# A change to a kernel

A Trainium2 kernel in Tile for eight cores. Each change is traced through the code before it is run; then its result is given, and at the end why.

## The inputs

From the reference program:

~~~python
kernel_name = 'mk_metaformer_d1_conv_nchw96_r2_35d614'
~~~

The reference program's inputs, by name, type and shape, before any split over the cores:

~~~text
x: bfloat16 [4, 48, 128, 128]
L0_conv_w_pc: bfloat16 [12, 12, 3, 3]
L0_conv_w_in: bfloat16 [254, 48, 1, 1]
L0_conv_fft_w: bfloat16 [254, 1, 1, 8, 5]
L0_conv_w_out: bfloat16 [48, 127, 1, 1]
L0_ffn_W1: bfloat16 [192, 48]
L0_ffn_b1: bfloat16 [192]
L0_ffn_W2: bfloat16 [48, 192]
L0_ffn_b2: bfloat16 [48]
~~~

## The kernel

This version passes the check below.

~~~python
import numpy as np
import concourse.bass as bass
from concourse import mybir
from concourse.libnrt import PhysicalAddress, logical_to_physical_core_id
from concourse.replica_groups import get_dma_mask_from_physical
ACT = mybir.ActivationFunctionType
ALU = mybir.AluOpType
AX = mybir.AxisListType
F32, F16, BF16, U16 = mybir.dt.float32, mybir.dt.float16, mybir.dt.bfloat16, mybir.dt.uint16
NODE = 128
MAGIC = float(2**31)
GS = 16.0
def input_shard_spec():
    return {"x": (("core_a", "core_b"), None, None, None)}
def _basis():
    n = np.arange(8)
    B, idx, seen = [], [], set()
    for k1 in range(8):
        for k2 in range(8):
            if (k1, k2) in seen:
                continue
            m = ((-k1) % 8, (-k2) % 8)
            seen |= {(k1, k2), m}
            ph = 2 * np.pi * (k1 * n[:, None] + k2 * n[None, :]) / 8
            kk = (k1, k2) if k2 <= 4 else m
            c, s = np.cos(ph).ravel(), np.sin(ph).ravel()
            B.append(c / np.linalg.norm(c))
            idx.append(kk)
            if m != (k1, k2):
                B.append(s / np.linalg.norm(s))
                idx.append(kk)
    return np.array(B), idx
def _constants():
    B, idx = _basis()
    F = np.zeros((8, 2, 8, 2, 64))
    for p in range(2):
        F[:, p, :, p, :] = B.T.reshape(8, 8, 64)
    F = F.reshape(128, 128)
    G = F.T * GS
    sel = np.zeros((128, 128))
    for f, (a, b) in enumerate(idx):
        for p in range(2):
            if b in (0, 4):
                sel[a * 5 + b, p * 64 + f] += 0.5 / GS
                sel[((-a) % 8) * 5 + b, p * 64 + f] += 0.5 / GS
            else:
                sel[a * 5 + b, p * 64 + f] += 1.0 / GS
    C = 48 * np.eye(48) - 1
    Cm = np.zeros((128, 96))
    Cm[0:48, 0:48] = C
    Cm[64:112, 48:96] = C
    msk = np.zeros((128, 8))
    ex = np.zeros((128, 128))
    for e in range(2):
        for k in range(48):
            msk[e * 64 + k, e * 4 + k // 12] = 1
            ex[k % 12, e * 64 + k] = 1
    return np.concatenate([Cm, np.eye(128), ex, msk, F, G, sel], axis=1).astype(np.float16)
def kernel(tc, ins, outs):
    nc = tc.nc
    x, out = ins["x"], outs[0]
    V, S, P, T = nc.vector, nc.scalar, nc.gpsimd, nc.tensor
    cdata = _constants()
    cdram = nc.inline_tensor(cdata, name="kconst")
    mk = np.zeros((2, 128, 2), np.float32)
    mk[1, 112:, 0] = 1.0
    mk[0, :16, 1] = 1.0
    mdram = nc.inline_tensor(mk, name="kmask")
    zdram = nc.inline_tensor(np.zeros((16, 2048), np.float32), name="kzero")
    with (
        tc.sbuf_pool(name="persist", bufs=1) as pp,
        tc.sbuf_pool(name="work", bufs=2) as wp,
        tc.psum_pool(name="ps", bufs=1) as ps,
    ):
        def bank(tag="m"):
            return ps.tile([128, 512], F32, name=tag, tag=tag, bufs={"z": 2, "ab": 3, "d": 1, "m": 2}[tag])
        def after(later, earlier):
            tc.add_manual_dep(later.ins, earlier.ins.name,
                              mybir.DependencyInfo(mybir.DependencyClass.NoSync, mybir.DependencyReason.DATA),
                              reason="accumulation groups of one bank in turn")
        pid = nc.sync.partition_id()
        half = nc.sync.snap(pid % 2)
        xr = pp.tile([128, 4, 8, 8, 16], BF16, name="xr")
        xs = pp.tile([128, 4, 8, 8, 16], BF16, name="xs")
        xh = pp.tile([48, 8, 8, 16], BF16, name="xh")
        masks = pp.tile([128, 2], F32, name="masks")
        cs = pp.tile([128, cdata.shape[1]], F16, name="cs")
        V.memset(xh[:], 0.0)
        NC1 = 96 + 128 + 128 + 8
        nc.scalar.dma_start(out=cs[:, 0:NC1], in_=cdram[:, 0:NC1])
        for p in (48, 112):
            nc.scalar.dma_start(out=xr[p:p + 16].rearrange("p q r w c -> p (q r w c)").bitcast(F32), in_=zdram[:, :])
        xv = x[0, :, bass.ds(half * 64, 64), :].rearrange("c (q s r) w -> c q s (r w)", q=4, s=2)
        for q0, q1 in ((0, 1), (1, 2), (2, 4)):
            for s in range(2):
                nc.sync.dma_start(out=xr[s * 64:s * 64 + 48, q0:q1].rearrange("p q r w c -> p q (r w c)"),
                                  in_=xv[:, q0:q1, s])
        for r in (0, 7):
            nc.sync.dma_start(out=xh[:, :, r, :],
                              in_=x[0, :, bass.ds(64 - half, 1), :].rearrange("c r (w k) -> c (r w) k", k=16))
        nc.sync.dma_start(out=masks[:], in_=mdram[bass.ds(half, 1), :, :].rearrange("o p k -> (o p) k"))
        Cm, I, Ex, Msk = cs[:, 0:96], cs[:, 96:224], cs[:, 224:352], cs[:, 352:360]
        Fm, Gm, Sel = cs[:, 360:488], cs[:, 488:616], cs[:, 616:744]
        wi = pp.tile([128, 2, 48], BF16, name="wi")
        fw = pp.tile([128, 2, 40], BF16, name="fw")
        wo = pp.tile([48, 128], BF16, name="wo")
        w1a = pp.tile([128, 48], BF16, name="w1a")
        w1c = pp.tile([64, 48], BF16, name="w1c")
        w2 = pp.tile([48, 192], BF16, name="w2")
        wpc = pp.tile([12, 12, 9], BF16, name="wpc")
        b1r = pp.tile([1, 192], BF16, name="b1r")
        b2r = pp.tile([1, 48], BF16, name="b2r")
        P.memset(wo[:, 96:128], 0.0)
        w_in, fft, w_out = ins["L0_conv_w_in"], ins["L0_conv_fft_w"], ins["L0_conv_w_out"]
        W1, b1, W2, b2 = ins["L0_ffn_W1"], ins["L0_ffn_b1"], ins["L0_ffn_W2"], ins["L0_ffn_b2"]
        w_in2 = w_in[:, :, :, :].rearrange("o c a b -> o (c a b)")
        fft2 = fft[:, :, :, :, :].rearrange("o a b r c -> o (a b r c)")
        nc.scalar.dma_start(out=wpc[:], in_=ins["L0_conv_w_pc"][:, :, :, :].rearrange("o i a b -> o i (a b)"))
        nc.scalar.dma_start(out=cs[:, NC1:], in_=cdram[:, NC1:])
        for h in range(2):
            nc.gpsimd.dma_start(out=wi[:, h, :], in_=w_in2[126 * h:126 * h + 128, :])
            nc.gpsimd.dma_start(out=fw[:, h, :], in_=fft2[126 * h:126 * h + 128, :])
        nc.scalar.dma_start(out=wo[:, 0:127], in_=w_out[:, :, :, :].rearrange("o c a b -> o (c a b)"))
        nc.scalar.dma_start(out=w1a[:], in_=W1[0:128, :])
        nc.scalar.dma_start(out=w1c[:], in_=W1[128:192, :])
        nc.scalar.dma_start(out=w2[:], in_=W2[:, :])
        nc.scalar.dma_start(out=b1r[:], in_=b1[:].rearrange("(o p) -> o p", o=1))
        nc.scalar.dma_start(out=b2r[:], in_=b2[:].rearrange("(o p) -> o p", o=1))
        def quant(dst, src):
            V.tensor_scalar(out=dst.bitcast(U16), in0=src.bitcast(U16), scalar1=MAGIC, scalar2=MAGIC,
                            op0=ALU.add, op1=ALU.subtract)
        xt = pp.tile([128, 4, 8, 2, 64], F16, name="xt")
        xt12 = pp.tile([128, 960], F16, name="xt12")
        P.memset(xt[:, :, :, :, 48:64], 0.0)
        x12 = xt12[:].rearrange("p (w g c) -> p w g c", w=8, g=10)
        ss = pp.tile([128, 80], F32, name="ss1")
        rst = pp.tile([128, 80], F32, name="rst1")
        neghalf = pp.tile([128, 16], F32, name="neghalf")
        eps1 = pp.tile([128, 1], F32, name="eps1")
        dummy = pp.tile([128, 2], F32, name="dummy")
        V.memset(eps1[:], 2304.0e-6)
        V.memset(neghalf[:], -0.5)
        S.activation(out=dummy[:, 0:1], in_=eps1[:], func=ACT.Sqrt)
        def rstd1(k):
            S.activation(out=rst[:, k], in_=ss[:, k], func=ACT.Sqrt, bias=eps1[:], scale=1.0 / 48)
            V.reciprocal(out=rst[:, k], in_=rst[:, k])
        def ln1(q):
            V.tensor_copy(out=xs[:, q].rearrange("p w r c -> p r w c"), in_=xr[:, q])
            dps = []
            for w0 in (0, 4):
                dp = bank()
                dps.append(dp)
                for j in range(4):
                    T.matmul(dp[:, j * 96:(j + 1) * 96], lhsT=xs[:, q, w0 + j].rearrange("p r c -> p (r c)"), rhs=Cm,
                             start=True, stop=True)
                k0 = q * 16 + w0 * 2
                sq = wp.tile([128, 384], F32, name="sq", bufs=4)
                S.activation(out=sq[:], in_=dp[:, 0:384], func=ACT.Square)
                V.tensor_reduce(out=ss[:, k0:k0 + 8], in_=sq[:].rearrange("p (k c) -> p k c", c=48), axis=AX.X, op=ALU.add)
            rstd1(slice(q * 16, q * 16 + 16))
            for w0, dp in zip((0, 4), dps):
                k0 = q * 16 + w0 * 2
                d4 = dp[:, 0:384].rearrange("p (w s c) -> p w s c", w=4, s=2)
                r4 = rst[:, k0:k0 + 8].rearrange("p (w s) -> p w s", s=2).unsqueeze(3)
                V.tensor_tensor(out=x12[:, w0:w0 + 4, 1 + 2 * q:3 + 2 * q, :], in0=d4[:, :, :, 0:12],
                                in1=r4.to_broadcast([128, 4, 2, 12]), op=ALU.mult)
                V.tensor_tensor(out=xt[:, q, w0:w0 + 4, :, 12:48], in0=d4[:, :, :, 12:48],
                                in1=r4.to_broadcast([128, 4, 2, 36]), op=ALU.mult)
        def ln1_halo():
            xhp = bank()
            for w in range(8):
                T.matmul(xhp[:, w * 48:(w + 1) * 48], lhsT=xh[:, w].rearrange("p r c -> p (r c)"), rhs=Cm[0:48, 0:48],
                         start=True, stop=True)
            sq = wp.tile([128, 384], F32, name="sq", bufs=4)
            S.activation(out=sq[:], in_=xhp[:, 0:384], func=ACT.Square)
            V.tensor_reduce(out=ss[:, 64:72], in_=sq[:].rearrange("p (w c) -> p w c", w=8), axis=AX.X, op=ALU.add)
            rstd1(slice(64, 72))
            for e in range(2):
                rm = pp.tile([128, 8], F32, name=f"rm{e}")
                V.tensor_scalar(out=rm[:], in0=rst[:, 64:72], scalar1=masks[:, e:e + 1], scalar2=None, op0=ALU.mult)
                V.tensor_tensor(out=x12[:, :, 9 * e, :],
                                in0=xhp[:, 0:384].rearrange("p (w c) -> p w c", w=8)[:, :, 0:12],
                                in1=rm[:].unsqueeze(2).to_broadcast([128, 8, 12]), op=ALU.mult)
        wblk = pp.tile([128, 9, 2, 64], F16, name="wblk")
        P.memset(wblk[:], 0.0)
        w12 = pp.tile([12, 9, 12], F16, name="w12")
        def conv_weights():
            wa = bank()
            for t in range(9):
                T.matmul(wa[0:12, t * 12:(t + 1) * 12], lhsT=wpc[:, :, t], rhs=I[0:12, 0:12], start=True, stop=True)
            V.tensor_copy(out=w12[:].rearrange("p t o -> p (t o)"), in_=wa[0:12, 0:108])
            wb = bank()
            T.matmul(wb[:, 0:108], lhsT=Ex[0:12, :], rhs=w12[:].rearrange("p t o -> p (t o)"), start=True, stop=True)
            for e in range(2):
                V.tensor_tensor(
                    out=wblk[:, :, e, 0:48].rearrange("p t (g o) -> p t g o", g=4),
                    in0=wb[:, 0:108].rearrange("p (t o) -> p t o", o=12).unsqueeze(2).to_broadcast([128, 9, 4, 12]),
                    in1=Msk[:, e * 4:e * 4 + 4].unsqueeze(1).unsqueeze(3).to_broadcast([128, 9, 4, 12]), op=ALU.mult)
        XPs, cvs = [], []
        for h in range(2):
            XPs.append(pp.tile([128, 6, 130], F16, name=f"XP{h}"))
            cvs.append(pp.tile([128, 8, 64], F16, name=f"cv{h}"))
            P.memset(XPs[h][:], 0.0)
        def conv(h):
            XP, cv = XPs[h], cvs[h]
            for w0 in (0, 4):
                tp = bank()
                prev = None
                for j in range(4):
                    b = (w0 + j) * 120 + (1 + 4 * h) * 12
                    for e in range(2):
                        rows = slice(e * 64, e * 64 + 48)
                        c0 = j * 96
                        own = (16, 96, 0, 80) if e == 0 else (0, 80, 48, 128)
                        halo = (0, 16, -12, 112, 128) if e == 0 else (80, 96, 12, 0, 16)
                        m = T.matmul(tp[rows, c0 + own[0]:c0 + own[1]], lhsT=xt12[:, b:b + 48],
                                     rhs=I[:, own[2]:own[3]], start=True, stop=True)
                        T.matmul(tp[rows, c0 + halo[0]:c0 + halo[1]], lhsT=xt12[:, b + halo[2]:b + halo[2] + 48],
                                 rhs=I[:, halo[3]:halo[4]], start=True, stop=True)
                for e in range(2):
                    rows = slice(e * 64, e * 64 + 48)
                    S.copy(out=XP[rows, :, 1 + w0 * 16:65 + w0 * 16].rearrange("p r (w c) -> p w r c", c=16),
                           in_=tp[rows, 0:384].rearrange("p (w r c) -> p w r c", w=4, r=6))
            cp = bank()
            for t in range(9):
                dy, dx = t // 3, t % 3
                T.matmul(cp[:], lhsT=wblk[:, t].rearrange("p e c -> p (e c)"),
                         rhs=XP[:, dy:dy + 4, dx:dx + 128], start=t == 0, stop=t == 8)
            S.copy(out=cv[:].rearrange("p w (r c) -> p r w c", r=4),
                   in_=cp[:].rearrange("p (r w c) -> p r w c", r=4, w=8))
            tb = bank()
            for w in range(8):
                for e in range(2):
                    T.matmul(tb[e * 64:e * 64 + 64, w * 48:w * 48 + 48], lhsT=cv[:, w], rhs=I[:, e * 64:e * 64 + 48],
                             start=True, stop=True)
            for k in range(2):
                S.copy(out=xt[:, 2 * h + k, :, :, 0:12],
                       in_=tb[:, 0:384].rearrange("p (w k s c) -> p k w s c", w=8, k=2, s=2)[:, k])
        WinT = pp.tile([128, 2, 2, 128], F16, name="WinT")
        fwT = pp.tile([40, 2, 128], F16, name="fwT")
        Wf = pp.tile([128, 256], F32, name="Wf")
        woT = pp.tile([128, 2, 128], F16, name="woT")
        cwT = pp.tile([128, 48], F16, name="cwT")
        w1r = pp.tile([128, 3, 128], F16, name="w1r")
        W1T = pp.tile([128, 3, 128], F16, name="W1T")
        w2r = pp.tile([128, 3, 128], F16, name="w2r")
        W2T = pp.tile([128, 3, 128], F16, name="W2T")
        bq = pp.tile([128, 3], F32, name="bq")
        b16 = pp.tile([128, 3], F16, name="b16")
        for t in (WinT, woT, w1r, w2r, fwT, b16):
            P.memset(t[:], 0.0)
        def weights_a():
            wps = bank()
            for d in range(2):
                r = slice(d * 64, d * 64 + 48)
                for h in range(2):
                    T.matmul(wps[r, h * 128:h * 128 + 127], lhsT=wi[:, h, :], rhs=I[:, h:h + 127], start=True, stop=True)
                V.tensor_copy(out=WinT[r, d, :, 0:127],
                              in_=wps[r, 0:256].rearrange("p (h c) -> p h c", h=2)[:, :, 0:127])
            fps = bank()
            for h in range(2):
                T.matmul(fps[0:40, h * 128:h * 128 + 127], lhsT=fw[:, h, :], rhs=I[:, h:h + 127], start=True, stop=True)
            V.tensor_copy(out=fwT[:, :, 0:127], in_=fps[0:40, 0:256].rearrange("p (h c) -> p h c", h=2)[:, :, 0:127])
            fps2 = bank()
            T.matmul(fps2[:, 0:256], lhsT=Sel[0:40, :], rhs=fwT[:].rearrange("p h c -> p (h c)"), start=True, stop=True)
            V.tensor_copy(out=Wf[:], in_=fps2[:, 0:256])
        def weights_b():
            wps = bank()
            T.matmul(wps[:, 0:48], lhsT=wo[:, :], rhs=I[0:48, 0:48], start=True, stop=True)
            T.matmul(wps[:, 64:112], lhsT=wo[:, :], rhs=Cm[0:48, 0:48], start=True, stop=True)
            S.mul(out=woT[:, 0, 0:48], in_=wps[:, 0:48], mul=GS)
            S.mul(out=woT[:, 1, 64:112], in_=wps[:, 0:48], mul=GS)
            S.mul(out=cwT[:], in_=wps[:, 64:112], mul=GS)
            w1p, w2p, bp = bank(), bank(), bank()
            T.matmul(w2p[:, 0:48], lhsT=w2[:, 0:128], rhs=I[0:48, 0:48], start=True, stop=True)
            T.matmul(bp[:, 0:1], lhsT=b1r[:, 0:128], rhs=I[0:1, 0:1], start=True, stop=True)
            for d in range(2):
                r, rf = slice(d * 64, d * 64 + 48), slice(d * 64, d * 64 + 64)
                T.matmul(w1p[r, 0:128], lhsT=w1a[:], rhs=I, start=True, stop=True)
                T.matmul(w1p[r, 128:192], lhsT=w1c[:], rhs=I[0:64, 0:64], start=True, stop=True)
                S.copy(out=w1r[r, d, :], in_=w1p[r, 0:128])
                S.copy(out=w1r[r, 2, d * 64:d * 64 + 64], in_=w1p[r, 128:192])
                T.matmul(w2p[rf, 64:112], lhsT=w2[:, 128:192], rhs=I[0:48, 0:48], start=True, stop=True)
                S.copy(out=w2r[:, d, d * 64:d * 64 + 48], in_=w2p[:, 0:48])
                S.copy(out=w2r[rf, 2, d * 64:d * 64 + 48], in_=w2p[rf, 64:112])
                T.matmul(bp[rf, 1:2], lhsT=b1r[:, 128:192], rhs=I[0:1, 0:1], start=True, stop=True)
                T.matmul(bp[r, 2:3], lhsT=b2r[:, :], rhs=I[0:1, 0:1], start=True, stop=True)
                S.copy(out=b16[r, 2:3], in_=bp[r, 2:3])
            S.copy(out=b16[:, 0:2], in_=bp[:, 0:2])
            quant(W1T[:], w1r[:])
            quant(W2T[:], w2r[:])
            quant(b16[:], b16[:])
            V.tensor_copy(out=bq[:], in_=b16[:])
        tqs = []
        for k in range(3):
            tqs.append(pp.tile([128, 4, 2, 64], F16, name=f"tq{k}"))
            P.memset(tqs[k][:, :, :, 48:64], 0.0)
        XF, zf, g, dps, rs2, tT, h16, hq, yb, obs = {}, {}, {}, {}, {}, {}, {}, {}, {}, {}
        xsf = xs[:].rearrange("p q w r c -> p (q w) (r c)")
        xtf = xt[:].rearrange("p q w s c -> p (q w) (s c)")
        def dft(u):
            fp = bank()
            for j in range(4):
                T.matmul(fp[:, j * 128:(j + 1) * 128], lhsT=xtf[:, u * 4 + j], rhs=Fm, start=True, stop=True)
            XF[u] = wp.tile([128, 4, 128], F16, name="XF")
            S.copy(out=XF[u][:].rearrange("p w f -> p (w f)"), in_=fp[:])
            zf[u] = wp.tile([128, 4, 2, 256], F16, name="zf")
            g[u] = wp.tile([128, 2, 4, 128], F16, name="g", bufs=4)
        def spec(u, j):
            zp = bank("z")
            T.matmul(zp[:], lhsT=XF[u][:, j, :], rhs=WinT[:].rearrange("p s h c -> p (s h c)"), start=True, stop=True)
            V.tensor_tensor(out=zf[u][:, j], in0=zp[:].rearrange("p (s c) -> p s c", s=2),
                            in1=Wf[:].unsqueeze(1).to_broadcast([128, 2, 256]), op=ALU.mult)
        def gate(u, s):
            ap_, bp_ = bank("ab"), bank("ab")
            for k, t in ((0, ap_), (1, bp_)):
                for j in range(4):
                    T.matmul(t[:, j * 128:(j + 1) * 128], lhsT=zf[u][:, j, s, k * 128:k * 128 + 128], rhs=Gm,
                             start=True, stop=True)
            ga = wp.tile([128, 512], F16, name="ga")
            S.activation(out=ga[:], in_=ap_[:], func=ACT.Gelu)
            V.scalar_tensor_tensor(out=g[u][:, s].rearrange("p w k -> p (w k)"), in0=bp_[:],
                                   scalar=1.0 / GS, in1=ga[:], op0=ALU.mult, op1=ALU.mult)
        def ln2_stats(u):
            dp = dps[u] = bank("d")
            prev = None
            for j in range(4):
                for s in range(2):
                    c0 = j * 96 + s * 48
                    m0 = T.matmul(dp[:, c0:c0 + 48], lhsT=xsf[:, u * 4 + j], rhs=Cm[:, s * 48:s * 48 + 48],
                                  start=True, stop=False)
                    m1 = T.matmul(dp[:, c0:c0 + 48], lhsT=g[u][:, s, j], rhs=cwT[:], start=False, stop=True)
                    if prev is not None:
                        after(m0, prev)
                    prev = m1
            sq2 = wp.tile([128, 384], F32, name="sq2")
            ss2 = wp.tile([128, 8], F32, name="ss2")
            rs2[u] = wp.tile([128, 8], F32, name="rs2")
            S.activation(out=sq2[:], in_=dp[:, 0:384], func=ACT.Square)
            V.tensor_reduce(out=ss2[:], in_=sq2[:].rearrange("p (k c) -> p k c", c=48), axis=AX.X, op=ALU.add)
            P.tensor_scalar(out=rs2[u][:], in0=ss2[:], scalar1=1.0 / 48, scalar2=2304.0e-5, op0=ALU.mult, op1=ALU.add)
            P.tensor_tensor(out=rs2[u][:], in0=rs2[u][:], in1=neghalf[:, 0:8], op=ALU.pow)
        def ln2_norm(u):
            tn = wp.tile([128, 4, 2, 48], F16, name="tn")
            V.tensor_tensor(out=tn[:], in0=dps[u][:, 0:384].rearrange("p (w s c) -> p w s c", w=4, s=2),
                            in1=rs2[u][:].rearrange("p (w s) -> p w s", s=2).unsqueeze(3).to_broadcast([128, 4, 2, 48]),
                            op=ALU.mult)
            quant(tqs[u % 3][:, :, :, 0:48], tn[:])
        def ffn_in(u):
            tp = bank()
            for j in range(4):
                T.matmul(tp[:, j * 128:(j + 1) * 128], lhsT=tqs[u % 3][:, j].rearrange("p s c -> p (s c)"), rhs=I,
                         start=True, stop=True)
            tT[u] = wp.tile([128, 512], F16, name="tT")
            S.copy(out=tT[u][:], in_=tp[:])
            h16[u] = wp.tile([128, 3, 512], F16, name="h16")
            hq[u] = wp.tile([128, 3, 512], F16, name="hq")
        def ffn_h(u, m):
            hps = bank()
            T.matmul(hps[:], lhsT=W1T[:, m], rhs=tT[u][:], start=True, stop=True)
            S.copy(out=h16[u][:, m], in_=hps[:])
        def relu(u, m):
            k, c = (slice(0, 2), 0) if m == 0 else (slice(2, 3), 1)
            V.tensor_scalar(out=h16[u][:, k], in0=h16[u][:, k], scalar1=bq[:, c:c + 1], scalar2=0.0, op0=ALU.add, op1=ALU.max)
            if m:
                quant(hq[u][:], h16[u][:])
        def ffn_out(u):
            yp = bank()
            for m in range(3):
                T.matmul(yp[:], lhsT=W2T[:, m], rhs=hq[u][:, m], start=m == 0, stop=m == 2)
            y16 = wp.tile([128, 512], F16, name="y16")
            S.copy(out=y16[:], in_=yp[:])
            yb[u] = wp.tile([128, 512], F16, name="yb")
            V.tensor_scalar(out=yb[u][:], in0=y16[:], scalar1=bq[:, 2:3], scalar2=None, op0=ALU.add)
        def result(u):
            q, w0 = u // 2, u % 2 * 4
            if u % 2 == 0:
                obs[q] = wp.tile([128, 8, 8, 16], BF16, name="ob")
            xp2 = bank()
            for s in range(2):
                T.matmul(xp2[:], lhsT=woT[:, s], rhs=g[u][:, s].rearrange("p w k -> p (w k)"), start=s == 0, stop=False)
            T.matmul(xp2[:], lhsT=I, rhs=xs[:, q, w0:w0 + 4].rearrange("p w r c -> p (w r c)"), start=False, stop=True)
            V.tensor_tensor(out=obs[q][:, :, w0:w0 + 4, :].rearrange("p r w c -> p w r c"),
                            in0=xp2[:].rearrange("p (w r c) -> p w r c", w=4, r=8),
                            in1=yb[u][:].rearrange("p (w r c) -> p w r c", w=4, r=8), op=ALU.add)
        def step(t):
            u, v, w = t, t - 1, t - 2
            U, VV, W = 0 <= u < 8, 0 <= v < 8, 0 <= w < 8
            if U:
                spec(u, 0)
            if W:
                ln2_norm(w)
            if U:
                spec(u, 1)
            if VV:
                gate(v, 0)
            if W:
                ffn_in(w)
            if U:
                spec(u, 2)
            if VV:
                gate(v, 1)
            if W:
                ffn_h(w, 0)
                ffn_h(w, 1)
            if U:
                spec(u, 3)
            if W:
                relu(w, 0)
                ffn_h(w, 2)
                relu(w, 1)
            if 0 <= u + 1 < 8:
                dft(u + 1)
            if VV:
                ln2_stats(v)
            if W:
                ffn_out(w)
                result(w)
        recv = pp.tile([128, 8, 4, 1024], BF16, name="recv")
        ov = out[:, :, :, :].rearrange("b c (h q s r) w -> q s c b h (r w)", h=2, q=4, s=2)
        def send(cc, q, ob):
            obf = ob[:].rearrange("p r w c -> p (r w c)")
            for arm in tc.SwitchCoreId([mybir.EngineType.Pool, mybir.EngineType.SP], n=NODE):
                me = arm.logical % 8
                root = logical_to_physical_core_id(arm.logical - me, arm.node_id_4, trn_type="TRN2")
                if me == 0:
                    n = sum(
                        get_dma_mask_from_physical(
                            logical_to_physical_core_id(arm.logical + r, arm.node_id_4, trn_type="TRN2"), root
                        ).bit_count() for r in range(1, 8))
                    for s in range(2):
                        nc.sync.dma_start(out=ov[q, s, :, 0, 0], in_=obf[s * 64:s * 64 + 48])
                    if q == 0:
                        cc.wait_entry_barrier(synchronizes=[recv[:]])
                    cc.wait_inc(cc.sems[q], n, acquire=[recv[:]])
                    for s in range(2):
                        r = slice(s * 64, s * 64 + 48)
                        nc.sync.dma_start(out=ov[q, s, :, :, 1], in_=recv[r, 1:8:2, q])
                        nc.sync.dma_start(out=ov[q, s, :, 1:4, 0], in_=recv[r, 2:8:2, q])
                else:
                    pa = PhysicalAddress.from_phys(root, node_id=arm.node_id_4)
                    cc.remote_dma(recv[:, me, q, :], obf,
                                  remote_sem=cc.sems[q], pid=pa.pnc, routing_id=pa.rid,
                                  dma_engine_mask=get_dma_mask_from_physical(int(arm) % 128, root))
        with tc.collective(replica_groups=[list(range(8))], shared_outs=[recv[:]], sems=4) as cc:
            conv_weights()
            ln1(0)
            ln1(1)
            ln1_halo()
            ln1(2)
            conv(0)
            ln1(3)
            S.activation(out=dummy[:, 1:2], in_=rst[:, 63:64], func=ACT.Gelu)
            weights_a()
            weights_b()
            ENG = {mybir.EngineType.PE, mybir.EngineType.Activation, mybir.EngineType.DVE}
            with tc.manual_schedule(engines=ENG):
                dft(0)
                conv(1)
                for q in range(4):
                    for t in ((0, 1, 2, 3), (4, 5), (6, 7), (8, 9))[q]:
                        step(t)
                    send(cc, q, obs[q])
~~~

## The check

Each version is built for the chip and then run in the instruction-level simulator with its race detector on. The run must end, and the outputs must be finite and agree with the reference within bounds. A version can fail by a data race, a semaphore race, a deadlock, NaN or inf, wrong values, a read of memory that it has not written, or a refusal by the build. The simulator fills memory that was never written with NaN and refuses most reads of bytes that still belong to an earlier tile. Tile gives a tile its slot at its first write; tiles of one tag take their slots in the order in which the code first writes them, while other ready work may be reordered; a deadlock over slots is found when the kernel is built.

## Change 1, to the kernel above

~~~diff
--- before.py
+++ after.py
@@ -87,18 +87,21 @@
         cs = pp.tile([128, cdata.shape[1]], F16, name="cs")
         V.memset(xh[:], 0.0)
         NC1 = 96 + 128 + 128 + 8
+        wpc = pp.tile([12, 12, 9], BF16, name="wpc")
         nc.scalar.dma_start(out=cs[:, 0:NC1], in_=cdram[:, 0:NC1])
+        nc.scalar.dma_start(out=wpc[:], in_=ins["L0_conv_w_pc"][:, :, :, :].rearrange("o i a b -> o i (a b)"))
         for p in (48, 112):
             nc.scalar.dma_start(out=xr[p:p + 16].rearrange("p q r w c -> p (q r w c)").bitcast(F32), in_=zdram[:, :])
         xv = x[0, :, bass.ds(half * 64, 64), :].rearrange("c (q s r) w -> c q s (r w)", q=4, s=2)
-        for q0, q1 in ((0, 1), (1, 2), (2, 4)):
+        for q0, q1 in ((0, 1), (1, 2), (2, 3), (3, 4)):
             for s in range(2):
                 nc.sync.dma_start(out=xr[s * 64:s * 64 + 48, q0:q1].rearrange("p q r w c -> p q (r w c)"),
                                   in_=xv[:, q0:q1, s])
-        for r in (0, 7):
-            nc.sync.dma_start(out=xh[:, :, r, :],
-                              in_=x[0, :, bass.ds(64 - half, 1), :].rearrange("c r (w k) -> c (r w) k", k=16))
-        nc.sync.dma_start(out=masks[:], in_=mdram[bass.ds(half, 1), :, :].rearrange("o p k -> (o p) k"))
+            if q0 == 1:
+                for r in (0, 7):
+                    nc.sync.dma_start(out=xh[:, :, r, :],
+                                      in_=x[0, :, bass.ds(64 - half, 1), :].rearrange("c r (w k) -> c (r w) k", k=16))
+                nc.sync.dma_start(out=masks[:], in_=mdram[bass.ds(half, 1), :, :].rearrange("o p k -> (o p) k"))
         Cm, I, Ex, Msk = cs[:, 0:96], cs[:, 96:224], cs[:, 224:352], cs[:, 352:360]
         Fm, Gm, Sel = cs[:, 360:488], cs[:, 488:616], cs[:, 616:744]
         wi = pp.tile([128, 2, 48], BF16, name="wi")
@@ -107,7 +110,6 @@
         w1a = pp.tile([128, 48], BF16, name="w1a")
         w1c = pp.tile([64, 48], BF16, name="w1c")
         w2 = pp.tile([48, 192], BF16, name="w2")
-        wpc = pp.tile([12, 12, 9], BF16, name="wpc")
         b1r = pp.tile([1, 192], BF16, name="b1r")
         b2r = pp.tile([1, 48], BF16, name="b2r")
         P.memset(wo[:, 96:128], 0.0)
@@ -115,24 +117,24 @@
         W1, b1, W2, b2 = ins["L0_ffn_W1"], ins["L0_ffn_b1"], ins["L0_ffn_W2"], ins["L0_ffn_b2"]
         w_in2 = w_in[:, :, :, :].rearrange("o c a b -> o (c a b)")
         fft2 = fft[:, :, :, :, :].rearrange("o a b r c -> o (a b r c)")
-        nc.scalar.dma_start(out=wpc[:], in_=ins["L0_conv_w_pc"][:, :, :, :].rearrange("o i a b -> o i (a b)"))
-        nc.scalar.dma_start(out=cs[:, NC1:], in_=cdram[:, NC1:])
+        nc.sync.dma_start(out=cs[:, NC1:], in_=cdram[:, NC1:])
         for h in range(2):
             nc.gpsimd.dma_start(out=wi[:, h, :], in_=w_in2[126 * h:126 * h + 128, :])
             nc.gpsimd.dma_start(out=fw[:, h, :], in_=fft2[126 * h:126 * h + 128, :])
-        nc.scalar.dma_start(out=wo[:, 0:127], in_=w_out[:, :, :, :].rearrange("o c a b -> o (c a b)"))
-        nc.scalar.dma_start(out=w1a[:], in_=W1[0:128, :])
-        nc.scalar.dma_start(out=w1c[:], in_=W1[128:192, :])
-        nc.scalar.dma_start(out=w2[:], in_=W2[:, :])
-        nc.scalar.dma_start(out=b1r[:], in_=b1[:].rearrange("(o p) -> o p", o=1))
-        nc.scalar.dma_start(out=b2r[:], in_=b2[:].rearrange("(o p) -> o p", o=1))
+        nc.sync.dma_start(out=wo[:, 0:127], in_=w_out[:, :, :, :].rearrange("o c a b -> o (c a b)"))
+        nc.sync.dma_start(out=w1a[:], in_=W1[0:128, :])
+        nc.sync.dma_start(out=w1c[:], in_=W1[128:192, :])
+        nc.sync.dma_start(out=w2[:], in_=W2[:, :])
+        nc.sync.dma_start(out=b1r[:], in_=b1[:].rearrange("(o p) -> o p", o=1))
+        nc.sync.dma_start(out=b2r[:], in_=b2[:].rearrange("(o p) -> o p", o=1))
         def quant(dst, src):
             V.tensor_scalar(out=dst.bitcast(U16), in0=src.bitcast(U16), scalar1=MAGIC, scalar2=MAGIC,
                             op0=ALU.add, op1=ALU.subtract)
         xt = pp.tile([128, 4, 8, 2, 64], F16, name="xt")
-        xt12 = pp.tile([128, 960], F16, name="xt12")
+        xt12 = pp.tile([128, 976], F16, name="xt12")
         P.memset(xt[:, :, :, :, 48:64], 0.0)
-        x12 = xt12[:].rearrange("p (w g c) -> p w g c", w=8, g=10)
+        P.memset(xt12[:, 960:976], 0.0)
+        x12 = xt12[:, 0:960].rearrange("p (w g c) -> p w g c", w=8, g=10)
         ss = pp.tile([128, 80], F32, name="ss1")
         rst = pp.tile([128, 80], F32, name="rst1")
         neghalf = pp.tile([128, 16], F32, name="neghalf")
@@ -144,12 +146,11 @@
         def rstd1(k):
             S.activation(out=rst[:, k], in_=ss[:, k], func=ACT.Sqrt, bias=eps1[:], scale=1.0 / 48)
             V.reciprocal(out=rst[:, k], in_=rst[:, k])
-        def ln1(q):
-            V.tensor_copy(out=xs[:, q].rearrange("p w r c -> p r w c"), in_=xr[:, q])
-            dps = []
-            for w0 in (0, 4):
-                dp = bank()
-                dps.append(dp)
+        dp1 = {}
+        def ln1_stats(q, tags):
+            (V.tensor_copy if q < 2 else P.tensor_copy)(out=xs[:, q].rearrange("p w r c -> p r w c"), in_=xr[:, q])
+            dp1[q] = [bank(t) for t in tags]
+            for w0, dp in zip((0, 4), dp1[q]):
                 for j in range(4):
                     T.matmul(dp[:, j * 96:(j + 1) * 96], lhsT=xs[:, q, w0 + j].rearrange("p r c -> p (r c)"), rhs=Cm,
                              start=True, stop=True)
@@ -158,16 +159,17 @@
                 S.activation(out=sq[:], in_=dp[:, 0:384], func=ACT.Square)
                 V.tensor_reduce(out=ss[:, k0:k0 + 8], in_=sq[:].rearrange("p (k c) -> p k c", c=48), axis=AX.X, op=ALU.add)
             rstd1(slice(q * 16, q * 16 + 16))
-            for w0, dp in zip((0, 4), dps):
-                k0 = q * 16 + w0 * 2
-                d4 = dp[:, 0:384].rearrange("p (w s c) -> p w s c", w=4, s=2)
-                r4 = rst[:, k0:k0 + 8].rearrange("p (w s) -> p w s", s=2).unsqueeze(3)
-                V.tensor_tensor(out=x12[:, w0:w0 + 4, 1 + 2 * q:3 + 2 * q, :], in0=d4[:, :, :, 0:12],
-                                in1=r4.to_broadcast([128, 4, 2, 12]), op=ALU.mult)
-                V.tensor_tensor(out=xt[:, q, w0:w0 + 4, :, 12:48], in0=d4[:, :, :, 12:48],
-                                in1=r4.to_broadcast([128, 4, 2, 36]), op=ALU.mult)
+        def ln1_norm(q):
+            d4 = [dp[:, 0:384].rearrange("p (w s c) -> p w s c", w=4, s=2) for dp in dp1[q]]
+            r4 = [rst[:, q * 16 + k * 8:q * 16 + k * 8 + 8].rearrange("p (w s) -> p w s", s=2).unsqueeze(3) for k in range(2)]
+            for k in range(2):
+                V.tensor_tensor(out=x12[:, k * 4:k * 4 + 4, 1 + 2 * q:3 + 2 * q, :], in0=d4[k][:, :, :, 0:12],
+                                in1=r4[k].to_broadcast([128, 4, 2, 12]), op=ALU.mult)
+            for k in range(2):
+                V.tensor_tensor(out=xt[:, q, k * 4:k * 4 + 4, :, 12:48], in0=d4[k][:, :, :, 12:48],
+                                in1=r4[k].to_broadcast([128, 4, 2, 36]), op=ALU.mult)
         def ln1_halo():
-            xhp = bank()
+            xhp = bank("d")
             for w in range(8):
                 T.matmul(xhp[:, w * 48:(w + 1) * 48], lhsT=xh[:, w].rearrange("p r c -> p (r c)"), rhs=Cm[0:48, 0:48],
                          start=True, stop=True)
@@ -182,7 +184,7 @@
                                 in0=xhp[:, 0:384].rearrange("p (w c) -> p w c", w=8)[:, :, 0:12],
                                 in1=rm[:].unsqueeze(2).to_broadcast([128, 8, 12]), op=ALU.mult)
         wblk = pp.tile([128, 9, 2, 64], F16, name="wblk")
-        P.memset(wblk[:], 0.0)
+        P.memset(wblk[:, :, :, 48:64], 0.0)
         w12 = pp.tile([12, 9, 12], F16, name="w12")
         def conv_weights():
             wa = bank()
@@ -200,38 +202,37 @@
         for h in range(2):
             XPs.append(pp.tile([128, 6, 130], F16, name=f"XP{h}"))
             cvs.append(pp.tile([128, 8, 64], F16, name=f"cv{h}"))
-            P.memset(XPs[h][:], 0.0)
-        def conv(h):
-            XP, cv = XPs[h], cvs[h]
+            P.memset(XPs[h][:, :, 0:130:129], 0.0)
+        def conv_in(h):
+            XP = XPs[h]
             for w0 in (0, 4):
                 tp = bank()
-                prev = None
                 for j in range(4):
                     b = (w0 + j) * 120 + (1 + 4 * h) * 12
                     for e in range(2):
-                        rows = slice(e * 64, e * 64 + 48)
+                        rows = slice(e * 64, e * 64 + 64)
                         c0 = j * 96
                         own = (16, 96, 0, 80) if e == 0 else (0, 80, 48, 128)
                         halo = (0, 16, -12, 112, 128) if e == 0 else (80, 96, 12, 0, 16)
-                        m = T.matmul(tp[rows, c0 + own[0]:c0 + own[1]], lhsT=xt12[:, b:b + 48],
-                                     rhs=I[:, own[2]:own[3]], start=True, stop=True)
-                        T.matmul(tp[rows, c0 + halo[0]:c0 + halo[1]], lhsT=xt12[:, b + halo[2]:b + halo[2] + 48],
+                        T.matmul(tp[rows, c0 + own[0]:c0 + own[1]], lhsT=xt12[:, b:b + 64],
+                                 rhs=I[:, own[2]:own[3]], start=True, stop=True)
+                        T.matmul(tp[rows, c0 + halo[0]:c0 + halo[1]], lhsT=xt12[:, b + halo[2]:b + halo[2] + 64],
                                  rhs=I[:, halo[3]:halo[4]], start=True, stop=True)
-                for e in range(2):
-                    rows = slice(e * 64, e * 64 + 48)
-                    S.copy(out=XP[rows, :, 1 + w0 * 16:65 + w0 * 16].rearrange("p r (w c) -> p w r c", c=16),
-                           in_=tp[rows, 0:384].rearrange("p (w r c) -> p w r c", w=4, r=6))
-            cp = bank()
+                S.copy(out=XP[:, :, 1 + w0 * 16:65 + w0 * 16].rearrange("p r (w c) -> p w r c", c=16),
+                       in_=tp[:, 0:384].rearrange("p (w r c) -> p w r c", w=4, r=6))
+        def conv_taps(h, tag):
+            cp = bank(tag)
             for t in range(9):
                 dy, dx = t // 3, t % 3
                 T.matmul(cp[:], lhsT=wblk[:, t].rearrange("p e c -> p (e c)"),
-                         rhs=XP[:, dy:dy + 4, dx:dx + 128], start=t == 0, stop=t == 8)
-            S.copy(out=cv[:].rearrange("p w (r c) -> p r w c", r=4),
+                         rhs=XPs[h][:, dy:dy + 4, dx:dx + 128], start=t == 0, stop=t == 8)
+            S.copy(out=cvs[h][:].rearrange("p w (r c) -> p r w c", r=4),
                    in_=cp[:].rearrange("p (r w c) -> p r w c", r=4, w=8))
+        def conv_back(h):
             tb = bank()
             for w in range(8):
                 for e in range(2):
-                    T.matmul(tb[e * 64:e * 64 + 64, w * 48:w * 48 + 48], lhsT=cv[:, w], rhs=I[:, e * 64:e * 64 + 48],
+                    T.matmul(tb[e * 64:e * 64 + 64, w * 48:w * 48 + 48], lhsT=cvs[h][:, w], rhs=I[:, e * 64:e * 64 + 48],
                              start=True, stop=True)
             for k in range(2):
                 S.copy(out=xt[:, 2 * h + k, :, :, 0:12],
@@ -271,7 +272,7 @@
             S.mul(out=woT[:, 0, 0:48], in_=wps[:, 0:48], mul=GS)
             S.mul(out=woT[:, 1, 64:112], in_=wps[:, 0:48], mul=GS)
             S.mul(out=cwT[:], in_=wps[:, 64:112], mul=GS)
-            w1p, w2p, bp = bank(), bank(), bank()
+            w1p, w2p, bp = bank("ab"), bank("ab"), bank()
             T.matmul(w2p[:, 0:48], lhsT=w2[:, 0:128], rhs=I[0:48, 0:48], start=True, stop=True)
             T.matmul(bp[:, 0:1], lhsT=b1r[:, 0:128], rhs=I[0:1, 0:1], start=True, stop=True)
             for d in range(2):
@@ -309,8 +310,13 @@
         def spec(u, j):
             zp = bank("z")
             T.matmul(zp[:], lhsT=XF[u][:, j, :], rhs=WinT[:].rearrange("p s h c -> p (s h c)"), start=True, stop=True)
-            V.tensor_tensor(out=zf[u][:, j], in0=zp[:].rearrange("p (s c) -> p s c", s=2),
-                            in1=Wf[:].unsqueeze(1).to_broadcast([128, 2, 256]), op=ALU.mult)
+            if j % 2 == 0:
+                V.tensor_tensor(out=zf[u][:, j], in0=zp[:].rearrange("p (s c) -> p s c", s=2),
+                                in1=Wf[:].unsqueeze(1).to_broadcast([128, 2, 256]), op=ALU.mult)
+            else:
+                zc = wp.tile([128, 2, 256], F16, name="zc", bufs=4)
+                S.copy(out=zc[:].rearrange("p s c -> p (s c)"), in_=zp[:])
+                P.tensor_tensor(out=zf[u][:, j], in0=zc[:], in1=Wf[:].unsqueeze(1).to_broadcast([128, 2, 256]), op=ALU.mult)
         def gate(u, s):
             ap_, bp_ = bank("ab"), bank("ab")
             for k, t in ((0, ap_), (1, bp_)):
@@ -337,7 +343,13 @@
             ss2 = wp.tile([128, 8], F32, name="ss2")
             rs2[u] = wp.tile([128, 8], F32, name="rs2")
             S.activation(out=sq2[:], in_=dp[:, 0:384], func=ACT.Square)
-            V.tensor_reduce(out=ss2[:], in_=sq2[:].rearrange("p (k c) -> p k c", c=48), axis=AX.X, op=ALU.add)
+            s3 = sq2[:].rearrange("p (k c) -> p k c", c=48)
+            n = 24
+            while n >= 3:
+                P.tensor_tensor(out=s3[:, :, 0:n], in0=s3[:, :, 0:n], in1=s3[:, :, n:2 * n], op=ALU.add)
+                n //= 2
+            P.tensor_tensor(out=s3[:, :, 0], in0=s3[:, :, 0], in1=s3[:, :, 1], op=ALU.add)
+            P.tensor_tensor(out=ss2[:], in0=s3[:, :, 0], in1=s3[:, :, 2], op=ALU.add)
             P.tensor_scalar(out=rs2[u][:], in0=ss2[:], scalar1=1.0 / 48, scalar2=2304.0e-5, op0=ALU.mult, op1=ALU.add)
             P.tensor_tensor(out=rs2[u][:], in0=rs2[u][:], in1=neghalf[:, 0:8], op=ALU.pow)
         def ln2_norm(u):
@@ -443,21 +455,31 @@
                                   remote_sem=cc.sems[q], pid=pa.pnc, routing_id=pa.rid,
                                   dma_engine_mask=get_dma_mask_from_physical(int(arm) % 128, root))
         with tc.collective(replica_groups=[list(range(8))], shared_outs=[recv[:]], sems=4) as cc:
-            conv_weights()
-            ln1(0)
-            ln1(1)
-            ln1_halo()
-            ln1(2)
-            conv(0)
-            ln1(3)
-            S.activation(out=dummy[:, 1:2], in_=rst[:, 63:64], func=ACT.Gelu)
-            weights_a()
-            weights_b()
             ENG = {mybir.EngineType.PE, mybir.EngineType.Activation, mybir.EngineType.DVE}
             with tc.manual_schedule(engines=ENG):
+                conv_weights()
+                ln1_stats(0, ("ab", "ab"))
+                ln1_stats(1, ("z", "z"))
+                ln1_norm(0)
+                ln1_stats(2, ("ab", "m"))
+                ln1_norm(1)
+                ln1_halo()
+                ln1_norm(2)
+                conv_in(0)
+                ln1_stats(3, ("z", "z"))
+                S.activation(out=dummy[:, 1:2], in_=rst[:, 63:64], func=ACT.Gelu)
+                weights_a()
+                weights_b()
+                conv_taps(0, "ab")
+                ln1_norm(3)
+                conv_back(0)
                 dft(0)
-                conv(1)
                 for q in range(4):
                     for t in ((0, 1, 2, 3), (4, 5), (6, 7), (8, 9))[q]:
+                        if t == 1:
+                            conv_in(1)
+                            conv_taps(1, "ab")
                         step(t)
+                        if t == 1:
+                            conv_back(1)
                     send(cc, q, obs[q])
~~~

### Trace

1. The hunks in order.
- Loads: `wpc` moves earlier. The `xr` load of q 2..3 splits in two. The `xh` and `masks` loads move after q=1. The second half of `cs` and the weights move to the sync queue.
- `xt12` grows from 960 to 976 columns, with a Pool memset of 960:976. `x12` views columns 0:960.
- `ln1` splits into `ln1_stats(q, tags)` and `ln1_norm(q)`, with banks from "ab", "z" and "m". The `xs` copy for q>=2 goes to Pool. `ln1_halo` uses "d".
- The memsets of `wblk` and `XPs` shrink to 48:64 and to columns 0 and 129.
- `conv` splits into `conv_in`, `conv_taps` and `conv_back`. Its `lhsT` is 64 columns wide instead of 48, and one 128-row copy fills `XP`.
- `weights_b` takes two "ab" banks.
- `spec` sends odd j through `zc` (bufs=4) and a Pool multiply.
- `ln2_stats` sums by a Pool tree.
- The preamble moves inside `tc.manual_schedule`, with `conv_in(0)` before `ln1_norm(3)`. `conv_in(1)` and `conv_taps(1)` run before `step(1)`, and `conv_back(1)` after it.

2. Loads. Does each reader still have a writer? The `wpc` tile is allocated before its new DMA. Zeros still fill `xr` rows 48..63 and 112..127. The four q ranges 0..3 and both s values cover the other rows. `xh` is memset before rows 0 and 7 are loaded. Each DMA destination is a tracked tile, so Tile adds the waits on every queue. Closed.

3. `wblk`. Does its smaller memset leave a hole? The memset covers 48:64 for both e. `V.tensor_tensor(out=wblk[:, :, e, 0:48]...)` covers all 128 partitions and nine taps for e=0 and e=1. `wb[:, 0:108]` has 128 rows from `Ex[0:12, :]`. The tile is complete, and `Msk` makes rows 48..63 and 112..127 zero.

4. `XP`. Are all 130 columns written? `XPs[h][:, :, 0:130:129]` gives columns 0 and 129. The copies at w0=0 and w0=4 write 1..64 and 65..128. Each copies `tp[:, 0:384]`, so rows 48..63 and 112..127 now carry matmul results where zeros used to be. Everything in those rows must be finite, because a zero weight times NaN is NaN.

5. What do those rows read? Column block g of window w in `xt12` is w*120+12g .. w*120+12g+11. `ln1_norm(q)` writes blocks 1+2q and 2+2q, and `ln1_halo` writes blocks 0 and 9. So blocks 7 and 8, columns 84..107 of each window, come only from `ln1_norm(3)`.

6. `conv_in(0)`, with b = w*120+12. For w=0, b=12.
- Own: `xt12[:, b:b + 64]` is 12..75, blocks 1..6, written by norms 0, 1 and 2.
- Halo e=0 (offset -12): 0..63, blocks 0..5, also written.
- Halo e=1 (offset 12): `xt12[:, b + halo[2]:b + halo[2] + 64]` is 24..87. Columns 84..87 are the start of block 7.
- Middle, w=3: 384..447, with block 7 at 444. Last, w=7: 864..927, with block 7 at 924.
All eight windows read four columns of block 7. The old 48-wide read ended at 71 and stayed inside block 5.

7. Has anything written block 7 by then? The new order is `ln1_norm(2)`, `conv_in(0)`, `ln1_stats(3, ...)`, ..., `ln1_norm(3)`. The only memset of `xt12` is 960:976. The code traces the read first, so the later `ln1_norm(3)` write is held behind it as a write-after-read. PE and DVE also keep the written order inside `manual_schedule`. The read therefore finds never-written bytes on every schedule. `xt12` is a `pp` tile with its own name and bufs=1, so no earlier tile owned those bytes and they hold the NaN fill.

8. Where would the value go? The e=1 halo output is `tp[64:128, c0+80:c0+96]`. Columns 60..63 of the `lhsT` become rows 124..127. `S.copy(out=XP[:, ...])` puts them in r=5 of `XP`. `conv_taps(0)` reads r=5 at dy=2 for output row 3, and the contraction over all 128 partitions includes rows 124..127. The zeros of `wblk` do not remove NaN. The fault is not masked: `cvs[0]` and then `xt` of q 0 and 1 are hit.

9. `conv_in(1)`, with b = w*120+60. Its widest reach is the e=1 halo, w*120+72 .. w*120+135. At w=7 this is 912..975, inside 976 and covered by the memset. Other windows run into the next window's blocks 0 and 1, written by the halo and by norm 0. `conv_in(1)` follows `ln1_norm(3)`. The h=1 case closes; only h=0 lacks its data.

10. Could a bank deadlock stop the build earlier?
- "ab" has 3: stats 0 takes two and stats 2 takes one; `ln1_norm(0)` and `ln1_norm(2)` free them before `weights_b` and `conv_taps(0)` ask.
- "z" has 2: stats 1 takes both, `ln1_norm(1)` frees them, then stats 3 holds both until `ln1_norm(3)`, before any `spec`.
- "m" has 2: stats 2 takes one, freed by `ln1_norm(2)` before the second `tp` of `conv_in(0)`. `weights_a` and `weights_b` evacuate their own in order.
- "d": `ln1_halo` finishes before the first `ln2_stats`.
Each release stands ahead of the next request in its engine's order. No cycle appears.

11. New Pool work. `P.tensor_copy` on `xr`/`xs`, the `zc` multiply and the tree all use SBUF. The Trainium skill's PSUM page bars GpSimd from PSUM, and `S.copy(out=zc...)` moves the data out of `zp` first. The tree folds n=24, 12, 6, 3 and adds columns 0, 1 and 2, so all 48 terms are counted. Legal.

12. `conv_back(1)` after `step(1)`: `dft(2)` there reads q=1, written by `conv_back(0)`. `xt` of q 2 is first read by `dft(4)` in `step(3)`. In order.

13. Weighing: one fault stands, certain on every schedule. The widened e=1 halo operand of `conv_in(0)` reads columns 84..87 of each window before `ln1_norm(3)` writes them. NaN downstream is its consequence, so the forecast names the read of never-written memory, with NaN on the way as the nearest other description.

Verdict before the run: it reads memory that it has not written, or goes out of bounds (chance of passing: 4 in 100).

### Result

The version read memory that it had not written, or went out of bounds.

~~~text
concourse.bass_interp.WorkerFailure: Worker process crashed during simulation: 1 (exit code 1), 2 (exit code 1), 3 (exit code 1), 4 (exit code 1), 5 (exit code 1), 6 (exit code 1), 7 (exit code 1), 8 (exit code 1)
Worker 1 raised RuntimeError: Attempt to read data for sbuf tensor xt12_148 (id: 21) accessed memory that's partially uninitialized
(The other workers' errors are in this exception's `raised`, and on stderr.)
~~~

## Trying a fix

Steps 6 and 7 found this fault: `xt12_148` in the message is the tile `xt12`, whose columns 84..87 of each window `conv_in(0)` reads through the 64-wide operand before `ln1_norm(3)`. The lone memset, 960:976, must cover those bytes too, with finite values, without moving the norm.

~~~diff
--- before.py
+++ after.py
@@ -134,5 +134,5 @@
         xt12 = pp.tile([128, 976], F16, name="xt12")
         P.memset(xt[:, :, :, :, 48:64], 0.0)
-        P.memset(xt12[:, 960:976], 0.0)
+        P.memset(xt12[:], 0.0)
         x12 = xt12[:, 0:960].rearrange("p (w g c) -> p w g c", w=8, g=10)
         ss = pp.tile([128, 80], F32, name="ss1")
~~~

The memset precedes every norm in the code, so Tile orders it before their writes and before the early read. Columns 84..87 then give zeros in rows 124..127, which meet zero weights in `conv_taps(0)`; `ln1_norm(3)` later writes the real block 7. No tile or bank is added. The remaining risk is a second fault that the crash hid, in the Pool tree, the `zc` path or the bank order; the trace found none there. Chance of passing: 88 in 100.

The patched version passed the check.

The run shows that zeros written over the whole tile before the read are enough. By the counts in steps 6 and 9 only columns 84..87 of each window and the tail 960:976 need them. The run was not made on a chip. This is a cure: zeros replace unwritten bytes. It adds more order than four columns need: the first writes of the norms to blocks 1 to 8, and of `ln1_halo` to blocks 0 and 9, now wait for a wide Pool memset. Moving `ln1_stats(3, ...)` and `ln1_norm(3)` together ahead of `conv_in(0)` would also write those columns before the read; that order was not run.

## Why change 1 failed

The deciding rule is the checker's: a plain `T.matmul` read of memory that was never written is refused, even where a zero weight would discard the value. Before the change the 48-wide operand ended at column 71 of a window, the last of block 5, and only 48 rows per half were copied to `XP`, so `conv(0)` could stand ahead of `ln1(3)`.

On a chip (not run) leftover finite bytes would be multiplied by zero, while leftover NaN or inf patterns could spoil the sums.

The trace in hindsight. The forecast was right. Steps 6 and 7 decided it, and both hold. Step 1 is too broad where it says that the weights move to the sync queue: `wi` and `fw` stay on `nc.gpsimd` and `wpc` on `nc.scalar`. Nothing later rests on that. The result settles that the read of `xt12` is refused before the NaN path of step 8 can show. The pass of the patched version fits the closings on banks, the Pool tree and the order of `conv_back(1)`, though no run tested those hunks alone.

To carry over. When a matmul operand is widened to fill padding rows, recount the last column that it reads in every window, and check that each extra column is written before that read, even where a zero weight discards its product.
